# A change to a kernel

A Trainium2 kernel in Tile. Each change is traced through the code before it is run; then its result is given, and at the end why.

## The kernel

This version passes the check below. Parts that the changes do not touch are left out, as marked.

~~~python
from contextlib import ExitStack
import math
import concourse.bass as bass
import concourse.tile as tile
from concourse import mybir
from concourse.masks import make_identity
from concourse._compat import with_exitstack
F32 = mybir.dt.float32
F32R = mybir.dt.float32r
I32 = mybir.dt.int32
BF16 = mybir.dt.bfloat16
AF = mybir.ActivationFunctionType
ALU = mybir.AluOpType
P = 128
EG = 3
class EdgePlan:
    def __init__(self, n_nodes, n_tiles, n_free, nb):
# ... lines 18 to 21 left out
        self.window = []
        for j in range(n_tiles):
            lo = max((n for n in range(n_nodes) if edge_of(n, 1) <= j * P), default=0)
            hi = min((n for n in range(n_nodes) if edge_of(n, -1) > j * P + P - 1), default=n_nodes)
# ... lines 26 to 28 left out
        self.first = [b * P - (self.gap if b > 1 else 0) for b in range(nb)]
        self.size = [P - (self.gap if b == 1 else 0) for b in range(nb)]
        inner = [j for j in range(n_tiles) if set(self.blocks_of(j)) <= set(range(1, nb - 1))]
        self.group0, self.groups = inner[0], len(inner) // EG
        for j in range(self.group0, self.group0 + EG * self.groups, EG):
            self.window[j:j + EG] = [(self.window[j][0], self.window[j + EG - 1][1])] * EG
        self.s1, self.s8 = round(P / per_node), round(8 * P / per_node)
        starts = [self.s8 * (j // 8) + self.s1 * (j % 8) for j in range(n_tiles)]
        self.base = min(w[0] - s for w, s in zip(self.window, starts))
        self.width = max(w[1] - s for w, s in zip(self.window, starts)) - self.base
        self.starts = [s + self.base for s in starts]
        self.blocks = [self.blocks_of(j) for j in range(n_tiles)]
        self.window = [(self.row(lo), self.row(hi - 1) + 1) for lo, hi in self.window]
    def blocks_of(self, j):
        lo, hi = self.window[j]
        return list(range(self.row(lo) // P, self.row(hi - 1) // P + 1))
    def row(self, node):
        return node + (self.gap if node >= self.gap_at else 0)
class Plan:
# ... lines 48 to 50 left out
    def __init__(self, buffers):
        self.buffers, self.ops = dict(buffers), []
    def op(self, engine, us, fn, after=(), take=(), give=(), lag=0.08, rank=None, order=False):
        o = Plan.Op()
        o.engine, o.us, o.fn, o.take, o.give, o.lag, o.rank = engine, us, fn, list(take), list(give), lag, rank
        if engine == "PE":
            o.lag = max(lag, Plan.BEHIND)
        o.after = [(a, a.us if order and a.engine == engine else a.us + (0.0 if a.engine == engine == "PE" else a.lag))
                   for a in after if a is not None]
        o.n, o.at, o.nexts = len(self.ops), None, []
        for a, _ in o.after:
            a.nexts.append(o)
        self.ops.append(o)
        return o
    def emit(self):
        for o in reversed(self.ops):
            o.tail = o.us + o.lag + max((b.tail for b in o.nexts), default=0.0)
        order = self.times()
        for o in order:
            if o.fn:
                o.fn()
    def times(self):
        left, order, t = list(self.ops), [], 0.0
        free, buffers, back = {"POOL": 0.5}, dict(self.buffers), []
        key = lambda o: (o.rank if o.rank else (4, -o.tail), o.n)
        while left:
# ... lines 77 to 80 left out
            for o in left:
                if free.get(o.engine, 0.0) > t + 1e-6 or any(buffers[k] < o.take.count(k) for k in o.take):
                    continue
                if any(a.at is None or a.at + d > t + 1e-6 for a, d in o.after):
                    continue
                if o.engine not in can or key(o) < key(can[o.engine]):
                    can[o.engine] = o
            for o in can.values():
                if any(buffers[k] < o.take.count(k) for k in o.take):
                    continue
                o.at = t
                for k in o.take:
                    buffers[k] -= 1
                back += [(t + o.us + o.lag, k) for k in o.give]
                free[o.engine] = t + o.us
                left.remove(o)
                order.append(o)
            if not can:
                times = [e[0] for e in back] + list(free.values())
                times += [max(a.at + d for a, d in o.after) for o in left
                          if o.after and all(a.at is not None for a, _ in o.after)]
                t = min(x for x in times if x > t + 1e-6)
        return order
@with_exitstack
def gnn_layer(ctx, tc, x, edges, edge_groups, w_self, w_rel, w_ffn1, w_ffn2, rows_in, bf1_in, out, n_edges):
    nc = tc.nc
    N, D = out.shape
    R = w_rel.shape[0]
    F = w_ffn1.shape[1]
    NT = edges.shape[2]
    NB = -(-N // P)
    NP = NB * P
    KD = D // P
    KF = F // P
# ... lines 115 to 117 left out
    NC = R * NB
    HOTS = 4
    OUTER = (0, NB - 1)
    tiles_of = {b: [j for j in range(NT) if plan[j] == [b]] for b in OUTER}
    outer = [(b, tiles_of[b][0], len(tiles_of[b])) for b in OUTER]
    def window(b, j):
        return max(ep.window[j][0], b * P), min(ep.window[j][1], (b + 1) * P)
    PE, DVE, ACT = mybir.EngineType.PE, mybir.EngineType.DVE, mybir.EngineType.Activation
    const = ctx.enter_context(tc.tile_pool(name="const", bufs=1))
    work = ctx.enter_context(tc.tile_pool(name="work", bufs=2))
    dram = ctx.enter_context(tc.tile_pool(name="dram", bufs=1, space=bass.MemoryType.DRAM))
# ... lines 129 to 134 stand in the diff
    brel_bc = early.tile([P, R * D], F32, name="brel_bc")
    rows = const.tile([P, 6 * D], F32, name="rows")
    ed = const.tile([P, 4, NT], I32, name="ed")
    ws_sb = const.tile([P, KD, D], F32, name="ws_sb")
    bf1 = const.tile([P, KF], F32, name="bf1")
    w1_sb = const.tile([P, KD, F], F32, name="w1_sb")
    w2_sb = const.tile([P, KF, D], F32, name="w2_sb")
    def load_x(b0, b1):
        nc.sync.dma_start(xs[:, b0:b1, :], x[ep.first[b0]:ep.first[b0] + (b1 - b0) * P, :].rearrange("(b p) d -> p b d", p=P))
    def load_wr(r, ks=((0, KD),)):
        wr_sb.setdefault(r, None)
        if wr_sb[r] is None:
            wr_sb[r] = early.tile([P, KD, D], F32, tag="wr", name=f"wr_{r}", bufs=2)
        for k0, k1 in ks:
            nc.sync.dma_start(wr_sb[r][:, k0:k1, :],
                              w_rel[r, k0 * P:k1 * P, :].rearrange("(k p) n -> p k n", p=P))
    wr_sb = {}
    def load_rows(to, n0, n1):
        nc.sync.dma_start(to, bass.AP(tensor=rows_in.tensor, offset=rows_in.offset + n0,
                                      ap=[[0, P], [1, n1 - n0]]))
# ... lines 155 to 186 left out
    GROUP0, GROUPS = ep.group0, ep.groups
    INNER = NB - len(OUTER)
# ... lines 189 to 198 left out
    before = const.tile([P, P], F32, name="before")
# ... lines 200 to 224 left out
    def turn(in_, name, n=KD):
        p = ps.tile([P, KD, P], F32, tag="ps", name=f"tp_{name}")
# ... lines 227 to 229 left out
    def transposed(dest, in_, name):
        n = dest.shape[1]
        nc.scalar.copy(dest, turn(in_, name, n)[:, :n, :])
    z = const.tile([P, NB, D], F32, name="z")
    hT = [const.tile([P, KD, P], F32, tag="T", name=f"hT_{b}", bufs=NB) for b in range(NB)]
# ... lines 235 to 251 left out
    KEPT = 5
    kept = {}
    def table_rows(r, i, between=None):
        p = ps.tile([P, D], F32, tag="ps", name=f"pt_{r}_{i}")
        for k in range(KD):
            if k == KD // 2 and between:
                between()
            nc.tensor.matmul(p, hT[i][:, k, :], wr_sb[r][:, k, :],
                             start=(k == 0), stop=(k == KD - 1))
        c = r * NB + i
# ... lines 262 to 268 stand in the diff
        nc.sync.dma_start(table[row0:row0 + P, :], m)
    def self_part(i):
        p = []
        def half_of(k0):
            if k0 == 0:
                p.append(ps.tile([P, D], F32, tag="ps", name=f"pz_{i}"))
            for k in range(k0, k0 + KD // 2):
                nc.tensor.matmul(p[0], hT[i][:, k, :], ws_sb[:, k, :],
                                 start=(k == 0), stop=(k == KD - 1))
        def added():
            nc.vector.scalar_tensor_tensor(z[:, i, :], p[0], rx[:, i, 1:2], z[:, i, :],
                                           op0=ALU.mult, op1=ALU.add)
        return (lambda: half_of(0)), (lambda: half_of(KD // 2)), added
# ... lines 282 to 285 left out
    node_i = early.tile([P, 2, NT], I32, name="node_i")
    shift = early.tile([P, 2, NT], F32, name="shift")
    n_out = const.tile([1, 1], I32, name="n_out")
    lim = early.tile([P, 4, NT], F32, name="lim")
    limits = []
    for j in range(NT):
        b0, b1 = plan[j][0], plan[j][-1]
        limits.append(window(b0, j) if b0 == b1 and b0 in OUTER else (b0 * P, (b1 + 1) * P))
# ... lines 294 to 301 left out
    def count_outside():
# ... lines 303 to 308 left out
        def total():
            pcnt = ps.tile([P, D], F32, tag="ps", name="pcnt")
# ... lines 311 to 314 left out
    NE = sum(n for _, _, n in outer)
    GW = D // NC
    outer_tiles = [(b, j) for b, j0, n in outer for j in range(j0, j0 + n)]
    bank_of = []
    for b, j in outer_tiles:
        lo, hi = window(b, j)
        if not bank_of or bank_of[-1][0] != b or hi - bank_of[-1][1] > GW:
            bank_of.append([b, lo, hi])
# ... lines 323 to 334 stand in the diff
        nc.vector.tensor_scalar(shift, fl[:, 0:2, :], float(ep.gap_at), float(ep.gap), op0=ALU.is_ge, op1=ALU.mult)
        nc.vector.tensor_add(fl[:, 0:2, :], fl[:, 0:2, :], shift)
        nc.vector.tensor_copy(node_i, fl[:, 0:2, :])
        k = 0
        for b, j0, n in outer:
# ... lines 340 to 342 left out
            nc.vector.tensor_scalar(key[:, 2, to], lim[:, 0, at], float(b * P), None, op0=ALU.max)
            nc.vector.tensor_sub(key[:, 2, to], dst_f[:, at], key[:, 2, to])
            nc.vector.tensor_copy(w2[:, 0, to], wgt[:, at])
            nc.vector.tensor_sub(w2[:, 1, to], wgt[:, at], w2[:, 0, to].bitcast(F32))
            k += n
        nc.vector.tensor_copy(key[:, 0:2, :], ki)
        k = 0
        for _, j0, n in outer:
            to, at = slice(k, k + n), slice(j0, j0 + n)
            nc.vector.scalar_tensor_tensor(key[:, 1, to], typ_f[:, at], float(NB), key[:, 1, to],
                                           op0=ALU.mult, op1=ALU.add)
# ... lines 354 to 422 stand in the diff
    nc.gpsimd.iota(starts, pattern=[[ep.s8, -(-NT // 8)], [ep.s1, 8]], base=ep.base, channel_multiplier=0,
                   allow_small_or_imprecise_dtypes=True)
    dst_mod = const.tile([P, NT], F32, name="dst_mod")
    def degree_columns():
        nc.vector.tensor_sub(lim[:, 2, :], dst_f, starts.rearrange("p a b -> p (a b)")[:, :NT])
        nc.vector.tensor_sub(lim[:, 2, :], lim[:, 2, :], shift[:, 1, :])
        rel = early.tile([P, NT], BF16, name="rel")
# ... lines 430 to 444 left out
    def group_columns():
        first = grouped(dst_f)[:, :, 0:1].to_broadcast([P, GROUPS, EG - 1])
        nc.vector.scalar_tensor_tensor(wgt_g, grouped(dst_f)[:, :, 1:], 0.0, first, op0=ALU.add, op1=ALU.not_equal,
                                       accum_out=x_missing)
        nc.vector.tensor_tensor(wgt_g, grouped(dst_f)[:, :, 1:], first, op=ALU.is_equal)
# ... lines 450 to 454 left out
    def degree_hots(j0, nj, rel, row_w, w3):
        oc = early.tile([P, nj, W], BF16, tag="oc", name=f"oc_{j0}", bufs=len(chunks))
        nc.vector.tensor_tensor(oc, rel[:, j0:j0 + nj].unsqueeze(2).to_broadcast([P, nj, W]),
                                row_w.unsqueeze(1).to_broadcast([P, nj, W]), op=ALU.is_equal)
        return j0, nj, oc, w3
    pdeg = {}
    def degree_sums(j0, nj, oc, w3):
        for j in range(j0, j0 + nj):
            s = ep.starts[j]
            lo, hi = max(s, 0), min(s + W, NP)
            for q in range(lo // D, (hi - 1) // D + 1):
                a, z_ = max(lo, q * D), min(hi, (q + 1) * D)
                if q not in pdeg:
                    pool, tag = (ps_one, "one") if q == 0 else (ps, "ps")
                    pdeg[q] = pool.tile([P, D], F32, tag=tag, name=f"pdeg_{q}")
                    nc.tensor.matmul(pdeg[q][:4, :], zeros[:, :4], zeros, start=True, stop=False)
                last = j == NT - 1 or ep.starts[j + 1] >= (q + 1) * D
                nc.tensor.matmul(pdeg[q][:4, a - q * D:z_ - q * D], w3[:, j, :], oc[:, j - j0, a - s:z_ - s],
                                 start=False, stop=last)
    dg = const.tile([4, NP], F32, name="dg")
    counts = const.tile([P, NB - 1], F32, name="counts")
    def first_edges():
        first = ps.tile([P, D], F32, tag="ps", name="first_edges")
        nc.tensor.matmul(first[:, :INNER], before, counts[:, 1:], start=True, stop=False)
        for k in range(INNER):
            nc.tensor.matmul(first[:, k:INNER], all_ones, counts[:, :INNER - k], start=False, stop=(k == INNER - 1))
        near = 1.5 * 2.0 ** 23
        g = xw[:, 1, :]
        nc.vector.tensor_scalar(g, first[:, :INNER], -(GROUP0 * P + (EG - 1) / 2), 1.0 / EG, op0=ALU.add, op1=ALU.mult)
# ... lines 484 to 491 left out
    def first_columns():
# ... lines 493 to 498 left out
        nc.vector.tensor_tensor(x_on, x_cols[:, :, 1:, 1], of_node.unsqueeze(2).to_broadcast([P, INNER, EG - 1]),
                                op=ALU.is_equal)
        nc.vector.tensor_tensor(xw[:, 2, :], x_cols[:, :, 0, 1], of_node, op=ALU.not_equal)
        nc.vector.tensor_mul(x_on, x_on, xw[:, 2, :].unsqueeze(2).to_broadcast([P, INNER, EG - 1]))
# ... lines 503 to 505 left out
        nc.vector.tensor_mul(x_on, x_on, rdeg[:, 1:NB - 1].unsqueeze(2).to_broadcast([P, INNER, EG - 1]))
    def degree_end():
# ... lines 508 to 510 left out
        def spread_rows():
            pr = ps.tile([P, D], F32, tag="ps", name="pr")
            for b in range(NB):
                nc.tensor.transpose(pr[:, 4 * b:4 * b + 4], dg[:, ep.first[b]:ep.first[b] + P], ident[:4, :4])
            sums = pr[:, :4 * NB].rearrange("p (b k) -> p b k", k=4)
            nc.vector.memset(counts, 0.0)
            for b in range(NB - 2):
                n = ep.size[b]
                nc.vector.tensor_copy(counts[:n, b:b + 1], sums[:n, b, 3:4])
            nc.vector.tensor_copy(counts[:, NB - 2:NB - 1], sums[:, NB - 2, 3:4])
            nc.vector.reduce_sum(rdeg, sums[:, :, 0:3], axis=mybir.AxisListType.X)
            nc.vector.tensor_scalar(rdeg, rdeg, 1.0, None, op0=ALU.max)
            nc.vector.reciprocal(rdeg, rdeg)
        return spread_rows
    def rsqrt_steps(box, first):
# ... lines 526 to 536 left out
        return [("r0", "DVE", 0.36, guess, [first])] + [
            (f"r{i + 1}", "DVE", 0.40, lambda three=three: improve(three), [f"r{i}"])
            for i, three in enumerate((3.0, 12.0, 768.0))]
    def first_norm(zi, name, got, pool_pow=False):
# ... lines 541 to 545 left out
        def centred():
            got["a"] = edge.tile([P, D], F32, tag="ow", name=f"za_{name}", bufs=OW)
            nc.vector.scalar_tensor_tensor(got["a"], zi, got["mean"], g1_bc, op0=ALU.subtract, op1=ALU.mult)
        def scaled():
            got["x1"] = edge.tile([P, D], F32, tag="ow", name=f"x1_{name}", bufs=OW)
# ... lines 551 to 555 left out
        return [("st", "DVE", 0.68, stats_, []), ("mean", "DVE", 0.36, mean_, ["st"])] + rs + [
            ("a", "DVE", 0.70, centred, ["mean"]), ("x1", "DVE", 0.72, scaled, ["a", "r3"]),
            ("bias", "DVE", 0.66, bias, ["x1"])]
    def root_steps(box, first):
        def root():
            nc.scalar.activation(box["t"][:, 1:2], box["t"][:, 0:1], AF.Sqrt)
        def improve():
            v, y, a = (box["t"][:, j:j + 1] for j in range(3))
# ... lines 564 to 566 left out
        return [("root", "ACT", 0.25, root, [first]), ("r3", "DVE", 0.55, improve, ["root", "a"])]
    def feed_forward(x1T_b, box, members, name, halves=False):
# ... lines 569 to 571 left out
        def up(f):
            pu = pus[f] = ps.tile([P, D], F32, tag="ps", name=f"pu_{name}_{f}")
# ... lines 574 to 576 left out
        def act(f):
            nc.scalar.activation(box["gT"][:, f, :nn], pus[f][:, :nn], AF.Gelu, bias=bf1[:, f:f + 1])
        def down(i):
            at, zi, xi, store = members[i]
            n = at.stop - at.start
            cols = [slice(*c) for c in zip(cuts, cuts[1:])] if halves else [slice(0, D)]
            po, got = {}, {}
            def part(h, f0, f1):
                c = cols[h]
                w = c.stop - c.start
                if f0 == 0:
                    po[h] = ps.tile([P, D], F32, tag="ps", name=f"po_{name}_{i}_{h}")
                for f in range(f0, f1):
                    nc.tensor.matmul(po[h][:n, :w], box["gT"][:, f, at], w2_sb[:, f, c],
                                     start=(f == 0), stop=(f == KF - 1))
            def summed(h):
                c = cols[h]
                if h == 0:
                    got["y"] = edge.tile([P, D], F32, tag="ow", name=f"y_{name}_{i}", bufs=OW)
                    got["st"] = work.tile([P, 2, 6], F32, tag="bn", name=f"st_y{name}_{i}", bufs=HOTS)
# ... lines 597 to 601 left out
            def mean_():
                got["mean"], got["t"] = aggregate(got["st"][:, :len(cols), :], f"y{name}_{i}")
            def centred():
                got["a"] = edge.tile([P, D], F32, tag="ow", name=f"ya_{name}_{i}", bufs=OW)
# ... lines 606 to 613 left out
            parts = [(h, f, f + n_f, n_f * 0.87 * (cols[h].stop - cols[h].start) / D, lambda h=h, f=f: part(h, f, f + n_f))
                     for h in range(len(cols)) for f in range(0, KF, n_f)]
            norm = []
            for h in range(len(cols)):
                w = (cols[h].stop - cols[h].start) / D
                norm.append((f"y{h}", "DVE", 0.66 * w + (0.5 if n < P else 0.0), lambda h=h: summed(h),
                             [f"po{h}", "z"] + ([f"y{h - 1}"] if h else [])))
                norm.append((f"st{h}", "DVE", 0.70 * w, lambda h=h: stats_(h), [f"y{h}"]))
            norm.append(("mean", "DVE", 0.36, mean_, [f"st{h}" for h in range(len(cols))]))
            norm += [] if halves else rsqrt_steps(got, "mean")
            norm.append(("a", "DVE", 0.70, centred, ["mean"]))
            norm += root_steps(got, "mean") if halves else []
            norm.append(("scaled", "DVE", 0.72, scaled, ["a", "r3"]))
            norm.append(("stored", "SP", 0.0, None, ["scaled"]))
            return parts, norm
        return [(lambda f=f: up(f), lambda f=f: act(f)) for f in range(KF)], [down(i) for i in range(len(members))]
    def store_block(b, o, c):
        n, at = ep.size[b], ep.first[b]
        whole = n if n == P else n // 16 * 16
        nc.sync.dma_start(out[at:at + whole, c], o[:whole, c])
        if whole < n:
# ... lines 635 to 647 stand in the diff
    LA = 3
    CH = 2
# ... lines 650 to 657 stand in the diff
        stats = x_stats(0)
        def next_norm(i):
            nonlocal stats
            if i < NB:
                pre_norm(i, stats)
            if i + 1 < NB:
                stats = x_stats(i + 1)
        warm = ps_one.tile([P, D], F32, tag="one", name="warm")
        for _ in range(WARM):
            nc.tensor.matmul(warm, zeros[:, :P], zeros, start=True, stop=True)
        next_norm(0)
        hots, hots_1, hots_2, made = [], [], [], 0
# ... lines 670 to 673 left out
        for r in range(R):
            for i in range(NB):
                def next_transposed():
                    transposed(hT[i + 1], z[:, i + 1, :], f"h{i + 1}")
                    next_norm(i + 2)
                table_rows(r, i, next_transposed if r == 0 and i + 1 < NB else None)
                for made_ in hots_2:
                    outer_sums(*made_)
# ... lines 682 to 690 stand in the diff
                    edge_columns()
                    cols = degree_columns()
                    group_columns()
                if r == 3:
                    nc.vector.scalar_tensor_tensor(z[:, i, :], z[:, i, :], rx[:, i, 1:2], bself_bc,
# ... lines 696 to 700 left out
                if r >= 2 and i > 0 and made < len(chunks):
                    hots.append(degree_hots(*chunks[made], *cols))
# ... lines 703 to 706 left out
        for made_ in hots_2 + hots_1:
            outer_sums(*made_)
        for made_ in hots:
            degree_sums(*made_)
        spread_rows = degree_end()
    early_stack.close()
    edge = ctx.enter_context(tc.tile_pool(name="edge", bufs=3))
    of_sum = {}
    for j in range(NT):
        if len(plan[j]) > 1 or plan[j][0] not in OUTER:
# ... lines 717 to 735 stand in the diff
        s = op("PE", 1.735, second, after=[s], give=["T"], lag=0.25, rank=rank)
        own[b] = op("DVE", 0.68, added, after=[s], give=["ps"], rank=(0.6,) if b in OUTER else None)
    acc = {}
    adds = {b: [] for b in range(NB)}
    def gather(j, ms):
        ms[j] = edge.tile([P, D], F32, tag="ms", name=f"ms_{j}", bufs=MS)
        nc.gpsimd.indirect_dma_start(
            out=ms[j], out_offset=None, in_=table[:, :],
            in_offset=bass.IndirectOffsetOnAxis(ap=row_i[:, j:j + 1], axis=0))
    def first_row(j, ms, box):
        box["sum"] = edge.tile([P, D], F32, tag="es", name=f"es_{j}", bufs=ES)
        nc.vector.tensor_scalar(box["sum"], ms[j], wgt[:, j:j + 1], None, op0=ALU.mult)
    def row_added(j, ms, box):
        k, q = divmod(j - GROUP0, EG)
        nc.vector.scalar_tensor_tensor(box["sum"], ms[j], wgt_g[:, k, q - 1:q], box["sum"], op0=ALU.mult, op1=ALU.add)
    def edge_hots(bs, units, ohs):
        ng, j = len(units), units[0][0]
        ohs[0] = edge.tile([P, G, P], F32, tag="oh", name=f"oh_{j}", bufs=OHS)
# ... lines 754 to 758 left out
        nc.vector.tensor_tensor(
            ohs[0][:, :ng, :], d.unsqueeze(2).to_broadcast([P, ng, P]),
            row.unsqueeze(1).to_broadcast([P, ng, P]), op=ALU.is_equal)
    def edge_sum(bs, k, q, last, ohs, box):
        if k == 0:
            acc[bs] = ps_acc.tile([P, D], F32, tag="acc", name=f"acc{bs[0]}_{len(bs)}")
        nc.tensor.matmul(acc[bs], ohs[0][:, q, :], box["sum"], start=(k == 0), stop=last)
    def add_first(b, q, ms):
        nc.vector.scalar_tensor_tensor(z[:, b, :], ms[-b, q], x_on[:, b - 1, q:q + 1], z[:, b, :], op0=ALU.mult, op1=ALU.add)
    def gather_first(b, q, ms):
        ms[-b, q] = edge.tile([P, D], F32, tag="ms", name=f"ms_first{b}_{q}", bufs=MS)
        nc.gpsimd.indirect_dma_start(
            out=ms[-b, q], out_offset=None, in_=table[:, :],
            in_offset=bass.IndirectOffsetOnAxis(ap=x_row[:, b - 1, q:q + 1], axis=0))
    def add_to(b, of, rows_):
        nc.vector.scalar_tensor_tensor(z[rows_, b, :], of()[rows_, :], rdeg[rows_, b:b + 1], z[rows_, b, :],
                                       op0=ALU.mult, op1=ALU.add)
# ... lines 776 to 782 stand in the diff
        for j in tiles:
            if GROUP0 <= j < GROUP0 + EG * GROUPS and (j - GROUP0) % EG:
                units[-1].append(j)
            else:
                units.append([j])
        m, k0 = None, 0
        for b in range(1, NB - 1):
            if bs == ((b, b + 1) if b < NB - 2 else (b,)):
                for q in range(EG - 1):
                    g_last = op("POOL", GATHER, lambda b=b, q=q: gather_first(b, q, ms), after=[g_last, first_ready],
                                take=["ms"], lag=LAND, order=True, rank=(0, n))
                    adds[b].append(op("DVE", 0.75, lambda b=b, q=q: add_first(b, q, ms), after=[g_last, spread],
                                      give=["ms"], lag=SLACK, rank=(0.3, n)))
        for k, unit in enumerate(units):
            box, needs, got = {}, [], []
            rank = (0, n)
            if k == k0 or (k - k0) % G == 0 or len(unit) != len(units[k - 1]):
                k0 = k
                some = [u for u in units[k:k + G] if len(u) == len(unit)]
                ohs = [None]
                hots_op = op("DVE", 0.17 * len(some) + 0.03, lambda bs=bs, some=some, ohs=ohs: edge_hots(bs, some, ohs),
                             after=[g_before], take=["oh"], rank=(0.5, n))
# ... lines 805 to 811 stand in the diff
                got.append(g_last)
                n += 1
            h = None
            for q, (j, g) in enumerate(zip(unit, got)):
                if q == 0:
                    h = op("DVE", 0.43, lambda j=j, box=box: first_row(j, ms, box), after=[g], take=["es"], give=["ms"],
                           lag=SLACK, rank=rank)
                else:
                    h = op("DVE", 0.75, lambda j=j, box=box: row_added(j, ms, box), after=[g, h], give=["ms"],
                           lag=SLACK, rank=rank)
            end = unit is units[-1]
            m = op("PE", 0.87, lambda bs=bs, k=k, q=k - k0, end=end, ohs=ohs, box=box: edge_sum(bs, k, q, end, ohs, box),
                   after=[h, hots_op, m], take=["acc"] if k == 0 else [],
                   give=["es"] + (["oh"] if unit is some[-1] else []), lag=0.25, rank=rank)
        for q, b in enumerate(bs):
            half_ = slice(0, P) if len(bs) == 1 else slice(H, P) if q == 0 else slice(0, H)
            m = op("DVE", 0.72, lambda b=b, bs=bs, half_=half_: add_to(b, lambda: acc[bs], half_),
                   after=[m, spread], give=["acc"] if b == bs[-1] else [], rank=(0.3, n))
            adds[b].append(m)
    def chunk_load(c, n):
        t = edge.tile([P, CH, D], F32, tag="tr", name=f"tr_{c}", bufs=LA)
        kept.update({c + k: t[:, k, :] for k in range(n)})
        nc.sync.dma_start(t[:, :n, :], table[c * P:(c + n) * P, :].rearrange("(k p) d -> p k d", p=P))
    def chunk_sum(b, c, first, last):
# ... lines 836 to 859 stand in the diff
    sums_done = {}
    x1T = {}
    def copy_turned(p, b):
        x1T[b] = const.tile([P, KD, P], F32, tag="T", name=f"x1T_{b}", bufs=NB)
        nc.scalar.copy(x1T[b], p[0])
    for b in range(NB):
        got, dep = {}, adds[b]
        steps = first_norm(z[:, b, :], b, got, pool_pow=(b == inner[-1]))
        made = {}
        for name, eng, us, fn, needs in steps:
            made[name] = op(eng, us, fn, after=[made[a] for a in needs] if needs else dep + [own[b]],
                            lag=1.0 if name == "x1" and b != inner[-1] else 0.08, take=["ow"] * (2 if name in ("a", "x1") else 0),
                            give=["ow"] * {"x1": 2, "bias": 1}.get(name, 0),
                            rank=(0.4,) if b in OUTER and name != "bias" else None)
        p = [None]
        t = op("PE", 0.46, lambda got=got, p=p, b=b: p.__setitem__(0, turn(got["x1"], f"x1_{b}")),
               after=[made["x1"]], take=["ps"], give=["ow"], rank=(1,))
        turned[b] = op("ACT", 0.62, lambda p=p, b=b: copy_turned(p, b), after=[t], take=["T"], give=["ps"], rank=None)
# ... lines 878 to 880 left out
    for blocks in together:
        members, n = [], 0
        last = blocks == together[-1]
        for b in blocks:
            nb_ = ep.size[b]
            members.append((slice(n, n + nb_), z[:, b, :], xs[:, b, :], lambda o, c, b=b: store_block(b, o, c)))
            n += nb_
        box = {}
        def new_gT(box=box, name=blocks[0]):
            box["gT"] = edge.tile([P, KF, P], F32, tag="gT", name=f"gT_{name}", bufs=GT)
        ups, downs = feed_forward(lambda b=blocks[0]: x1T[b], box, members, blocks[0], halves=last)
        gel = []
        for f, (up, act) in enumerate(ups):
            d_last = op("PE", 1.66 if len(blocks) > 1 else 0.89,
                        (lambda up=up, new_gT=new_gT: (new_gT(), up())) if f == 0 else up,
                        after=[turned[b] for b in blocks] + [d_last], take=["ps"] + (["gT"] * 2 if f == 0 else []),
                        give=["T"] if f == KF - 1 else [], rank=None)
            gel.append(op("ACT", 0.46 if len(blocks) > 1 else 0.37, act, after=[d_last], give=["ps"], rank=None))
        if last:
            turned_g2 = [op("DVE", 0.4, lambda: nc.vector.tensor_scalar(g2_bc, g2_bc, -RS / 2, None, op0=ALU.mult),
                            after=turned_g2),
                         op("ACT", 1.5, lambda: nc.scalar.activation(root_of, ones, AF.Sqrt), after=gel)]
        for i, (parts, norm) in enumerate(downs):
            made, d = {}, d_last
            behind = down_last
            for h, f0, f1, us, fn in parts:
                d = op("PE", us, fn, after=gel[f0:f1] + [d, behind], take=["ps"] if f0 == 0 else [],
                       give=["gT"] * (2 // len(downs)) if f1 == KF and h == parts[-1][0] else [], rank=None)
                made[f"po{h}"] = down_last = d
            made["z"] = sums_done[blocks[i]]
            for name, eng, us, fn, needs in norm:
                made[name] = op(eng, us, fn, after=[made[a] for a in needs] + (turned_g2 if last and name == "mean" else []),
                                take=["ow"] * (2 if name in ("y0", "a") else 0),
                                give=["ps"] if name[0] == "y" else ["ow"] * 4 if name == "stored" else [], rank=None)
            if not last:
                turned_g2.append(made["a"])
    with tc.manual_schedule(engines={PE, DVE, ACT, mybir.EngineType.Pool, mybir.EngineType.SP}):
        todo.emit()
    with tc.If(at_["outside"] > 0):
# ... lines 920 to 924 left out
        with tc.For_i(0, NT, 1) as j:
# ... lines 926 to 930 left out
            gm = edge.tile([P, D], F32, tag="ow", name="gm", bufs=OW)
# ... lines 932 to 934 left out
            go = edge.tile([P, NP], F32, tag="gT", name="go", bufs=GT)
            nc.vector.tensor_scalar(go, node_row, gw[:, 0:1], gw[:, 1:2],
                                    op0=ALU.is_equal, op1=ALU.mult)
            pd = ps.tile([P, D], F32, tag="ps", name="pd")
            for b in range(NB):
                pg = ps_one.tile([P, D], F32, tag="one", name=f"pg{b}")
# ... lines 941 to 946 left out
        with tc.For_i(0, NB, 1) as b:
            xb = edge.tile([P, D], F32, tag="ms", name="xb", bufs=MS)
# ... lines 949 to 953 left out
            zb = edge.tile([P, D], F32, tag="ms", name="zb", bufs=MS)
            nc.vector.tensor_scalar(zb, xb, mean, 0.0, op0=ALU.subtract, op1=ALU.max)
            nc.vector.tensor_add(xb, xb, b2_bc)
            hT_ = const.tile([P, KD, P], F32, tag="T", name="hT_again", bufs=NB)
            transposed(hT_, zb, "h_again")
            pz = ps.tile([P, D], F32, tag="ps", name="pz_again")
# ... lines 960 to 965 left out
            ext = edge.tile([P, D], F32, tag="ms", name="ext", bufs=MS)
# ... lines 967 to 969 left out
            for _, _, _, step, _ in first_norm(zb, "again", got):
                step()
            x1T_ = const.tile([P, KD, P], F32, tag="T", name="x1T_again", bufs=NB)
            transposed(x1T_, got["x1"], "x1_again")
            box = {"gT": edge.tile([P, KF, P], F32, tag="gT", name="gT_again", bufs=GT)}
            ups, downs = feed_forward(
                lambda: x1T_, box,
# ... lines 977 to 980 left out
            for parts, norm in downs:
                for *_, step in parts:
                    step()
                for _, _, _, step, _ in norm:
                    if step:
                        step()
_WS = ["L0_gnn_W_self", "L0_gnn_W_rel", "L0_gnn_W_ffn1", "L0_gnn_W_ffn2"]
_ROWS = ["L0_gnn_b_rel", "L0_gnn_b_self", "L0_gnn_ln1_g", "L0_gnn_ln1_b", "L0_gnn_ln2_g",
         "L0_gnn_ln2_b", "L0_gnn_b_ffn2"]
_OUTS = [((625, 512), "float32")]
def kernel(**inputs):
# ... lines 992 to 998 stand in the diff
    nt = -(-n_edges // P)
    def tiled(v, fill):
        v = _np.concatenate([v, _np.full(nt * P - n_edges, fill, v.dtype)])
        v = v.reshape(nt, P).copy()
        at = slice(ep.group0, ep.group0 + EG * ep.groups)
        v[at] = v[at].reshape(ep.groups, P, EG).transpose(0, 2, 1).reshape(EG * ep.groups, P)
        return v.T
# ... lines 1006 to 1010 left out
    fields = fields[ep.group0 * P:(ep.group0 + EG * ep.groups) * P].reshape(ep.groups * P, 4 * EG)
# ... lines 1012 to 1017 left out
    bf1 = _np.ascontiguousarray(a["L0_gnn_b_ffn1"].reshape(-1, P).T)
    arrays, args = {}, []
    for name, v in [("x", x), ("edges", edges), ("edge_groups", edge_groups), *((k, a[k]) for k in _WS), ("rows", rows), ("bf1", bf1)]:
        arrays[f"in_{name}_dram"] = v
        args.append(nc.dram_tensor(f"in_{name}_dram", v.shape, mybir.dt.from_np(v.dtype), kind="ExternalInput").ap())
    for i, (shape, dtype) in enumerate(_OUTS):
        dt = mybir.dt.from_np(_np.dtype(dtype))
        args.append(nc.dram_tensor(f"out_{i}_dram", shape, dt, kind="ExternalOutput").ap())
# ... lines 1026 to 1029 left out
~~~

## The check

Each version is built for the chip and then run in the instruction-level simulator with its race detector on. The run must end, and the outputs must be finite and agree with the reference within bounds. A version can fail by a data race, a semaphore race, a deadlock, NaN or inf, wrong values, a read of memory that it has not written, or a refusal by the build. The simulator fills memory that was never written with NaN and refuses most reads of bytes that still belong to an earlier tile. Tile gives a tile its slot at its first write; tiles of one tag take their slots in the order in which the code first writes them, while other ready work may be reordered; a deadlock over slots is found when the kernel is built.

## Change 1, to the kernel above

~~~diff
--- before.py
+++ after.py
@@ -129,6 +129,7 @@
     ps = ctx.enter_context(tc.tile_pool(name="ps", bufs=4, space=bass.MemoryType.PSUM))
     ps_acc = ctx.enter_context(tc.tile_pool(name="ps_acc", bufs=2, space=bass.MemoryType.PSUM))
     ps_one = ctx.enter_context(tc.tile_pool(name="ps_one", bufs=2, space=bass.MemoryType.PSUM))
+    mid = ctx.enter_context(tc.tile_pool(name="mid", bufs=1))
     early_stack = ctx.enter_context(ExitStack())
     early = early_stack.enter_context(tc.tile_pool(name="early", bufs=1))
     xs = const.tile([P, NB, D], F32, name="xs")
@@ -262,7 +263,7 @@
         if c >= NC - KEPT:
             m = kept[c] = const.tile([P, D], F32, name=f"m_{c}")
         else:
-            m = early.tile([P, D], F32, tag="msg", name=f"m_{c}", bufs=2)
+            m = early.tile([P, D], F32, tag="msg", name=f"m_{c}", bufs=3)
         nc.vector.scalar_tensor_tensor(m, p, rx[:, i, 1:2], brel_bc[:, r * D:(r + 1) * D],
                                        op0=ALU.mult, op1=ALU.add)
         row0 = r * NP + i * P
@@ -323,12 +324,12 @@
         else:
             bank_of.append(bank_of[-1])
             bank_of[-1][2] = hi
-    key = early.tile([P, 3, NE], F32, name="key")
+    key = mid.tile([P, 3, NE], F32, name="key")
     sums_w = {}
-    key_row = early.tile([P, GW * NC], F32, name="key_row")
+    key_row = mid.tile([P, GW * NC], F32, name="key_row")
     nc.gpsimd.iota(key_row, pattern=[[1, GW * NC]], base=0, channel_multiplier=0,
                    allow_small_or_imprecise_dtypes=True)
-    w2 = early.tile([P, 2, NE], F32R, name="w2")
+    w2 = mid.tile([P, 2, NE], F32R, name="w2")
     def outer_columns():
         ki = key[:, 0:2, :].bitcast(I32)
         nc.vector.tensor_copy(fl, ed[:, 0:3, :])
@@ -354,69 +355,83 @@
             k += n
         nc.vector.scalar_tensor_tensor(key[:, 1, :], key[:, 2, :], float(NC), key[:, 1, :],
                                        op0=ALU.mult, op1=ALU.add)
-    bank = []
+    bank = {}
     def empty_bank(k):
         b, n0, n1 = bank_of[k]
-        p, t = bank[-1], early.tile([P, D], F32, tag="sum", name=f"sum_{b}_{n0}", bufs=3)
-        if b not in sums_w:
+        p, t = bank[b, n0], mid.tile([P, D], F32, tag="sum", name=f"sum_{b}_{n0}", bufs=SUM)
+        starts_ = b not in sums_w
+        if starts_:
             sums_w[b] = const.tile([P, NC, P], F32, name=f"sums_w{b}")
-            for a, e in ((0, n0 - b * P), (max(bk[2] for bk in bank_of if bk[0] == b) - b * P, P)):
-                for a_ in range(a, e, GW):
-                    n = min(GW, e - a_)
-                    nc.scalar.activation(sums_w[b][:, :, a_:a_ + n], key_row[:, :NC * n].rearrange(
-                        "p (c n) -> p c n", c=NC), AF.Copy, scale=0.0)
             both = n0
         else:
             m0, both, t_ = sums[-1]
-            nc.vector.tensor_add(t[:, :(both - n0) * NC], p[:, :(both - n0) * NC],
-                                 t_[:, (n0 - m0) * NC:(both - m0) * NC])
         sums.append((n0, n1, t))
-        if n1 > both:
-            nc.scalar.copy(t[:, (both - n0) * NC:(n1 - n0) * NC], p[:, (both - n0) * NC:(n1 - n0) * NC])
         end = bank_of[k + 1][1] if k + 1 < NE and bank_of[k + 1][0] == b else n1
-        nc.scalar.copy(sums_w[b][:, :, n0 - b * P:end - b * P].rearrange("p c n -> p n c"),
-                       t[:, :(end - n0) * NC].rearrange("p (n c) -> p n c", c=NC))
+        def added():
+            if not starts_:
+                nc.vector.tensor_add(t[:, :(both - n0) * NC], p[:, :(both - n0) * NC],
+                                     t_[:, (n0 - m0) * NC:(both - m0) * NC])
+        def copied():
+            if starts_:
+                for a, e in ((0, n0 - b * P), (max(bk[2] for bk in bank_of if bk[0] == b) - b * P, P)):
+                    for a_ in range(a, e, GW):
+                        n = min(GW, e - a_)
+                        nc.scalar.activation(sums_w[b][:, :, a_:a_ + n], key_row[:, :NC * n].rearrange(
+                            "p (c n) -> p c n", c=NC), AF.Copy, scale=0.0)
+            if n1 > both:
+                nc.scalar.copy(t[:, (both - n0) * NC:(n1 - n0) * NC], p[:, (both - n0) * NC:(n1 - n0) * NC])
+            nc.scalar.copy(sums_w[b][:, :, n0 - b * P:end - b * P].rearrange("p c n -> p n c"),
+                           t[:, :(end - n0) * NC].rearrange("p (n c) -> p n c", c=NC))
+        return added, copied
     sums = []
     def first_of_bank(k):
         return k == 0 or bank_of[k - 1] is not bank_of[k]
     OD_W = max(window(b, j)[1] - window(b, j)[0] for k, (b, j) in enumerate(outer_tiles) if not first_of_bank(k))
-    def outer_hots(k0, n):
-        oh = early.tile([P, 2, P], F32, tag="os", name=f"os_{k0}", bufs=2)
-        ohw = early.tile([P, 2, 2, P], F32R, tag="ohw", name=f"ohw_{k0}", bufs=OH)
-        nc.vector.tensor_tensor(oh[:, :n, :], key[:, 0, k0:k0 + n].unsqueeze(2).to_broadcast([P, n, P]),
+    def node_hots(k0, n, box):
+        box["oh"] = mid.tile([P, 2, P], F32, tag="os", name=f"os_{k0}", bufs=2)
+        nc.vector.tensor_tensor(box["oh"][:, :n, :], key[:, 0, k0:k0 + n].unsqueeze(2).to_broadcast([P, n, P]),
                                 node_row[:, :P].unsqueeze(1).to_broadcast([P, n, P]), op=ALU.is_equal)
-        ows = []
         for k in range(k0, k0 + n):
             b, j = outer_tiles[k]
             lo, hi = window(b, j)
             if first_of_bank(k):
                 hi = bank_of[k][2]
-            for part in range(2):
-                nc.scalar.activation(ohw[:, k - k0, part, :], oh[:, k - k0, :], AF.Copy,
-                                     scale=w2[:, part, k:k + 1].bitcast(F32))
-            if first_of_bank(k):
-                ow = early.tile([P, GW * NC], F32R, tag="od1", name=f"od_{k}", bufs=3)
+                ow = mid.tile([P, GW * NC], F32R, tag="od1", name=f"od_{k}", bufs=OD1)
             else:
-                ow = early.tile([P, OD_W * NC], F32R, tag="od", name=f"od_{k}", bufs=OD)
+                ow = mid.tile([P, OD_W * NC], F32R, tag="od", name=f"od_{k}", bufs=OD)
             nc.vector.tensor_scalar(ow[:, :(hi - lo) * NC], key_row[:, :(hi - lo) * NC], key[:, 1, k:k + 1],
                                     None, op0=ALU.is_equal)
-            ows.append(ow)
-        return k0, n, ohw, ows
-    def outer_sums(k0, n, ohw, ows):
-        for k, ow in zip(range(k0, k0 + n), ows):
-            _, n0, n1 = bank_of[k]
-            lo, hi = window(*outer_tiles[k])
-            last = k + 1 == NE or first_of_bank(k + 1)
-            if first_of_bank(k):
-                pool, tag = (ps_one, "one") if len(bank) % 3 == 2 else (ps_acc, "acc")
-                bank.append(pool.tile([P, D], F32, tag=tag, name=f"bank_{k}"))
+            box[k] = ow
+    def weighted_hots(k0, n, box):
+        box["ohw"] = mid.tile([P, 2, 2, P], F32R, tag="ohw", name=f"ohw_{k0}", bufs=OH)
+        for k in range(k0, k0 + n):
             for part in range(2):
-                start = part == 0 and first_of_bank(k)
-                end = n1 if start else hi
-                nc.tensor.matmul(bank[-1][:, (lo - n0) * NC:(end - n0) * NC], ohw[:, k - k0, part, :],
-                                 ow[:, :(end - lo) * NC], start=start, stop=(last and part == 1))
-            if last:
-                empty_bank(k)
+                nc.scalar.activation(box["ohw"][:, k - k0, part, :], box["oh"][:, k - k0, :], AF.Copy,
+                                     scale=w2[:, part, k:k + 1].bitcast(F32))
+    def last_of_bank(k):
+        return k + 1 == NE or first_of_bank(k + 1)
+    def outer_sum(k, k0, box, place):
+        b, n0, n1 = bank_of[k]
+        lo, hi = window(*outer_tiles[k])
+        if first_of_bank(k):
+            pool, tag = place()
+            bank[b, n0] = pool.tile([P, D], F32, tag=tag, name=f"bank_{k}")
+        for part in range(2):
+            start = part == 0 and first_of_bank(k)
+            end = n1 if start else hi
+            nc.tensor.matmul(bank[b, n0][:, (lo - n0) * NC:(end - n0) * NC], box["ohw"][:, k - k0, part, :],
+                             box[k][:, :(end - lo) * NC], start=start, stop=(last_of_bank(k) and part == 1))
+    def outer_hots(k0, n):
+        box = {}
+        node_hots(k0, n, box)
+        weighted_hots(k0, n, box)
+        return k0, n, box
+    def outer_sums(k0, n, box):
+        for k in range(k0, k0 + n):
+            outer_sum(k, k0, box, lambda: (ps_one, "one") if len(bank) % 3 == 2 else (ps_acc, "acc"))
+            if last_of_bank(k):
+                for step in empty_bank(k):
+                    step()
     rdeg = const.tile([P, NB], F32, name="rdeg")
     W = ep.width
     starts = early.tile([P, -(-NT // 8), 8], F32, name="starts")
@@ -635,13 +650,15 @@
             nc.scalar.dma_start(out[at + whole:at + n, c], o[whole:n, c])
     DG = 27
     MS = 6
-    OD = 5
-    OH = 4
+    OD = 4
+    OD1 = 2
+    OH = 3
+    SUM = 3
     WARM = 8
-    ES = 12
+    ES = 8
     LAND = 3.0
-    OHS = 5
-    OW = 6
+    OHS = 3
+    OW = 5
     GT = 2
     GATHER = 1.3
     SLACK = 1.2
@@ -650,8 +667,9 @@
     chunks = [(j0, min(DG, NT - j0)) for j0 in range(0, NT, DG)]
     groups, k = [], 0
     for _, _, n in outer:
-        groups += [(k + a, min(2, n - a)) for a in range(0, n, 2)]
+        groups.append([(k + a, min(2, n - a)) for a in range(0, n, 2)])
         k += n
+    groups, later_groups = groups
     with tc.manual_schedule(engines={PE, DVE, ACT, mybir.EngineType.Pool}):
         nc.scalar.activation(gelu_of, ones, AF.Gelu)
         group_constants()
@@ -682,9 +700,8 @@
                 hots_2, hots_1 = hots_1, []
                 if (r, i) == (0, 2):
                     outer_columns()
-                for _ in range(2):
-                    if (r, i) >= (0, 3) and groups:
-                        hots_1.append(outer_hots(*groups.pop(0)))
+                if (r, i) >= (0, 3) and groups:
+                    hots_1.append(outer_hots(*groups.pop(0)))
                 if (r, i) == (0, NB - 1):
                     set_limits(1)
                 if (r, i) == (2, 0):
@@ -717,19 +734,19 @@
             of_sum.setdefault(tuple(plan[j]), []).append(j)
     order_of = sorted(of_sum, key=lambda bs: (not set(bs) & set(OUTER), -bs[0] if set(bs) & set(OUTER) else bs))
     inner = [b for b in range(NB) if b not in OUTER]
-    together = [[OUTER[1]], [OUTER[0]]] + [[b] for b in inner]
+    together = [[OUTER[0]], [OUTER[1]]] + [[b] for b in inner]
     G = 4
-    todo = Plan(dict(ms=MS, es=ES, oh=OHS, tr=LA, ps=4, acc=2, one=2, ow=2 * OW, gT=2 * GT, T=0))
+    todo = Plan(dict(ms=MS, es=ES, oh=OHS, tr=LA, ps=4, acc=2, one=2, ow=2 * OW, gT=2 * GT, T=0, os=2, ohw=OH, od=OD, od1=OD1))
     op = todo.op
     at_ = {}
-    turned_down = op("PE", 0.4, lambda: at_.update(spread=spread_rows()), rank=(2, 0.5), take=["ps"])
-    spread = op("DVE", 1.2, None, after=[turned_down], give=["ps"], rank=(0.6,))
-    first_at = op("PE", 0.6, first_edges, after=[spread], take=["ps"], rank=(2, 0.6))
-    first_at = op("DVE", 0.6, None, after=[first_at], give=["ps"], rank=(0.6,))
+    turned_down = op("PE", 0.4, lambda: at_.update(spread=spread_rows()), rank=(0.01,), take=["ps"])
+    spread = op("DVE", 1.2, None, after=[turned_down], give=["ps"], rank=(0.01,))
+    first_at = op("PE", 0.6, first_edges, after=[spread], take=["ps"], rank=(0.01,))
+    first_at = op("DVE", 0.6, None, after=[first_at], give=["ps"], rank=(0.01,))
     def read_outside():
         at_["outside"] = nc.values_load(n_out[0:1, 0:1], min_val=0, max_val=4 * P * NT)
     own = {}
-    for n, b in enumerate((OUTER[1], OUTER[0], *inner)):
+    for n, b in enumerate((OUTER[0], OUTER[1], *inner)):
         first, second, added = self_part(b)
         rank = (2, 0.1 * n) if n < len(OUTER) else (5, n)
         s = op("PE", 1.735, first, take=["ps"], rank=rank)
@@ -776,7 +793,7 @@
     H = P // 2
     ms = {}
     g_last, g_before, n, first_ready = None, None, 0, None
-    AT_FIRST = 12
+    AT_FIRST = 20
     for bs in order_of:
         tiles = of_sum[bs]
         units = []
@@ -805,7 +822,7 @@
             for j in unit:
                 if n == AT_FIRST:
                     g_last = op("POOL", 3.6, load_first_edges, after=[g_last, first_at], lag=3.0, order=True, rank=rank)
-                    first_ready = op("DVE", 2.4, first_columns, after=[g_last], rank=(0.55,))
+                    first_ready = op("DVE", 2.4, first_columns, after=[g_last], rank=(0.2,))
                 g_before = g_last
                 g_last = op("POOL", GATHER, lambda j=j: gather(j, ms), after=[g_last], take=["ms"], lag=LAND, order=True,
                             rank=rank)
@@ -836,24 +853,43 @@
         if first:
             acc[b,] = ps_one.tile([P, D], F32, tag="one", name=f"acc{b}")
         nc.tensor.matmul(acc[b,], sums_w[b][:, c, :], kept[c], start=first, stop=last)
+    banked, before_, held = [], None, {}
+    for i, (k0, n_) in enumerate(later_groups):
+        box = {}
+        rank = (0.55, i)
+        big = sum(first_of_bank(k) for k in range(k0, k0 + n_))
+        h = op("DVE", 0.1 + 0.15 * n_ + 0.40 * n_, lambda k0=k0, n_=n_, box=box: node_hots(k0, n_, box),
+               take=["os"] + ["od1"] * big + ["od"] * (n_ - big), rank=rank)
+        h = op("ACT", 0.78 * n_, lambda k0=k0, n_=n_, box=box: weighted_hots(k0, n_, box), after=[h], take=["ohw"],
+               give=["os"], rank=(3, i))
+        for k in range(k0, k0 + n_):
+            first, last = first_of_bank(k), last_of_bank(k)
+            before_ = op("PE", 0.34, lambda k=k, k0=k0, box=box: outer_sum(k, k0, box, lambda: (ps, "ps")),
+                         after=[h, before_], take=["ps"] if first else [],
+                         give=["od1" if first else "od"] + (["ohw"] if k == k0 + n_ - 1 else []), lag=0.25, rank=(2, 1 + 0.01 * i))
+            if last:
+                steps = {}
+                e = op("DVE", 0.38, lambda k=k, steps=steps: (steps.update(zip("ac", empty_bank(k))), steps["a"]()),
+                       after=[before_], rank=(0.5, i))
+                banked.append(op("ACT", 1.05, lambda steps=steps: steps["c"](), after=[e], give=["ps"], rank=(2, i)))
     m, ld, t, here = {b: None for b in OUTER}, None, None, {}
     stay = list(range(NC - KEPT, NC))
-    for i, (b, c) in enumerate([(OUTER[1], c) for c in stay] + [(b, c) for c in range(NC - KEPT) for b in OUTER[::-1]]
-                               + [(OUTER[0], c) for c in stay]):
+    for i, (b, c) in enumerate([(OUTER[0], c) for c in stay] + [(b, c) for c in range(NC - KEPT) for b in OUTER]
+                               + [(OUTER[1], c) for c in stay]):
         if c not in here and c not in stay:
             n = min(CH, NC - KEPT - c)
             ld = op("SP", 0.3, lambda c=c, n=n: chunk_load(c, n), after=[ld], take=["tr"], lag=6.2, order=True,
                     rank=(0, i))
             here.update({c + k: ld for k in range(n)})
-        first, last = m[b] is None, c == (NC - KEPT - 1 if b == OUTER[1] else NC - 1)
+        first, last = m[b] is None, c == (NC - KEPT - 1 if b == OUTER[0] else NC - 1)
         m[b] = op("PE", 0.87, lambda b=b, c=c, first=first, last=last: chunk_sum(b, c, first, last),
-                  after=[m[b], here.get(c)], take=["one"] if first else [],
-                  give=["tr"] if b == OUTER[0] and c in here and (c % CH == CH - 1 or c == NC - KEPT - 1) else [], lag=0.25, rank=(2, 2 + 0.01 * i))
+                  after=[m[b], here.get(c), *(banked if b == OUTER[1] else [])], take=["one"] if first else [],
+                  give=["tr"] if b == OUTER[1] and c in here and (c % CH == CH - 1 or c == NC - KEPT - 1) else [], lag=0.25, rank=(2, 2 + 0.01 * i))
         if i == 8:
             t = op("PE", 0.1, lambda: total_outside(), after=[m[b], first_ready], take=["ps"], give=["ps"], lag=2.0, rank=(2, 2.085))
         if i == 16:
             op("PE", 0.1, read_outside, after=[t, m[b]], rank=(2, 2.165))
-    for b in (OUTER[1], OUTER[0]):
+    for b in OUTER:
         adds[b].append(op("DVE", 0.72, lambda b=b: add_to(b, lambda: acc[b,], slice(0, P)),
                           after=[m[b], spread], give=["one"], rank=(0.4,)))
     turned = {}
@@ -992,7 +1028,7 @@
     import numpy as _np
     import concourse.bacc as _bacc
     from concourse.bass_utils import run_bass_kernel_spmd as _run
-    nc = _bacc.Bacc("TRN2", target_bir_lowering=False, num_devices=1)
+    nc = _bacc.Bacc("TRN2", target_bir_lowering=False, num_devices=1, dynamic_dma_scratch_size=4096)
     a = {k: _np.ascontiguousarray(v) for k, v in inputs.items()}
     n_nodes = a["x"].shape[0]
     n_edges = a["src"].shape[0]
~~~

### Trace

1. The diff in order.
- Pool `mid` (SBUF) opens before `early`.
- Tag `msg` goes from 2 to 3 slots.
- `key`, `key_row` and `w2` move from `early` to `mid`.
- `bank` becomes a dict keyed `(b, n0)`. `empty_bank` now returns `added` (DVE) and `copied` (ACT). `outer_hots` splits into `node_hots` and `weighted_hots`; `outer_sums` splits into `outer_sum` calls with a chosen PSUM tag.
- OD 5→4, od1 3→2, OH 4→3, ES 12→8, OHS 5→3, OW 6→5, new SUM=3.
- `groups` becomes one list per outer block, and only the first is used early, one group per step.
- `together`, `own` and the chunk order are swapped; ranks change; AT_FIRST 12→20.
- A new Plan loop runs block 4's hots, sums, `added` and `copied`, using `ps` banks.
- The DMA scratch becomes 4096.

2. Does `groups, later_groups = groups` unpack? N = 625 gives NB = 5 and OUTER = (0, 4). `outer` has two entries, and the loop appends one list for each. The list is read before the rebinding, so two lists unpack. No group straddles the blocks, since each list is made from one `n`.

3. Are all early groups consumed? One is popped per `(r, i)` from (0, 3). Pending ones are flushed by `for made_ in hots_2 + hots_1`. `r == 3` occurs, so at least 17 steps exist. The number of block 0 groups depends on left-out lines. Block 4 begins with a new bank, because `bank_of[-1][0] != b`, so its first matmul has `start=True`.

4. Do late accesses touch a closed pool? `node_hots` reads `key`, `key_row` and `node_row`; `weighted_hots` reads `w2`. The first two and `w2` are in `mid`, which outlives `early_stack.close()`. `node_row` is still used by the final conditional code, so it too lives past that point. `outer_columns` at (0, 2) writes `key` and `w2` for all of NE. The `lim` and `fl` columns are consumed there, before the close.

5. Are the PSUM banks sound? The late `place` returns `(ps, "ps")`. The Plan takes `ps` at `first_of_bank` and gives it from the ACT copy. The first matmul covers `end = n1`, so it initialises the whole used range; the others accumulate in their own bank. The Trainium skill's PSUM page says `first_mm` clears the bits of a whole bank on the quadrants written, and only one group lives in each of these tiles. Closed by one tile per bank.

6. Does `chunk_sum` for block 4 read a complete `sums_w[4]`? Its `after` contains `*(banked if b == OUTER[1] else [])`, and every `copied` op is in `banked`. So all zero fills and copies are emitted earlier. For the chunks, block 0 goes first, block 4 gives `tr` on each second chunk, and the kept chunks for block 4 are last. `here.get(c)` is None for kept ones. This closes.

7. The two halves of `empty_bank` need more care. `added` for a bank after the first of its block reads
`t_[:, (n0 - m0) * NC:(both - m0) * NC]`,
with `m0, both, t_ = sums[-1]`, that is, the previous bank's range and tile. Who writes those columns? For the first bank of block 4, `starts_` is true: `added` does nothing, and `both = n0`. Its `t` is written only by `nc.scalar.copy(t[:, (both - n0) * NC:...` inside `copied`. For later banks, the tail `both..n1` is also written only by `copied`.

8. What orders `copied` of bank 1 before `added` of bank 2? The ops are
`e = op("DVE", 0.38, ..., after=[before_], rank=(0.5, i))` and
`banked.append(op("ACT", 1.05, ..., after=[e], give=["ps"], rank=(2, i)))`.
`e` of bank 2 waits only on the PE chain `before_`. The ACT op is in `banked`, which only `chunk_sum` consumes. No edge links them. Tile tracks dependencies in the order of emission, and `emit` calls `o.fn()` in planned time order. So if the plan places `e` of bank 2 first, the read is traced before the write and nothing repairs it. In the old code all of `empty_bank` ran in one call.

9. Can the planned times still put `copied` first? PE begins with the self parts at ranks (2, 0) and (2, 0.1): four halves of 1.735, about 6.9 us, plus 0.4 and 0.6 for the two rank 0.01 ops. All precede rank (2, 1 + ...). Meanwhile DVE takes about 1.2 us and ACT 1.56 us for each group of two, so roughly 1.2 + 3 × 1.56 = 5.9 us would fill all three `ohw`, if the `od1` and `od` buffers suffice. A backlog of up to six tiles may therefore wait for PE, unless higher-ranked DVE work slows it.

10. Bank lengths depend on left-out plan lines. The buffers `od1` = 2 and `od` = 4 for six tiles suggest about three tiles per bank; take three as an example. PE then runs tiles 0 to 5 at 0.34 us each. Let tile 1's release be time 0.
- Group 3 needs an `od1` and an `od`, free at 0, so `node_hots` may hold DVE from 0 to 1.2.
- `e` of bank 1 is ready at 0.34, starts at 1.2, and `copied` is ready at 1.66.
- ACT starts group 3's `weighted_hots` at 1.28 and is busy to 2.84, so `copied` of bank 1 starts at 2.84.
- Tile 5 releases at 1.36, so `e` of bank 2 starts on DVE at 1.58.
The bank 2 read is thus planned about 1.26 us before the write of its operand.

11. Does something else save it? Rank (2, i) puts `copied` ahead of hots on ACT only when both are ready; a running op is not preempted. DVE work of rank below 0.5, such as `first_row` and `row_added`, or an `edge_sum` on PE could delay `e` of bank 2. It could do so by chance, and no line requires it. With a free ACT the copy needs only 0.46 us after `e` starts, so longer banks may pass. A single-tile bank would fail even then, as `e` of bank 2 could follow at 0.38.

12. What would the early read see? The first bank's `t` has had no write at all, so it holds no written bytes and, by the rule on first writes, no slot yet. A later bank's `t` has its head written by `added` and its tail unwritten. Either way it is a read of memory never written, rather than a data race, since the write is traced later.

13. Remaining places. `sums` order is kept: the PE chain and the ranks (0.5, i) order the `e` ops. `sum` with 3 slots: bank 4's tile reuses bank 1's, whose readers are `added` of bank 2 and `copied` of bank 1. The space total cannot be formed, because R, NE and the window widths are left out; the edge tags shrink by 8 + 4 + 2 KiB, and the scratch is reduced. The Trainium skill does not say whether 4096 suffices for the 128-row gathers.

14. Forecast: the leading fault is the missing edge from `copied` of one bank to `added` of the next, met as a read of a `sum` tile not yet written. It depends on bank lengths and planned times, but the startup backlog makes it likely. Space and scratch size come behind it, with no line against them. If the version passes, the riskiest access is `t_` in `added`, saved only by the plan's timing.

Verdict before the run: it reads memory that it has not written, or goes out of bounds (chance of passing: 42 in 100).

### Result

The version read memory that it had not written, or went out of bounds.

~~~text
RuntimeError: Attempt to read data for sbuf tensor sum_4_520_1314 (id: 226) accessed memory that's potentially conflicting with
  - sum_0_31_640 (line 361, id: 117)
  - sum_0_68_764 (line 361, id: 145)
  - sum_0_98_879 (line 361, id: 169)
~~~

## Trying a fix

Steps 7, 8 and 12 found this: `sum_4_520` is a block 4 `sum` tile read through `t_` in `added` before the previous bank's `copied` was emitted. The three `sum_0` tiles are earlier `sum` tiles. A repair needs an edge from that ACT op to the next bank's `e`.

~~~diff
--- before.py
+++ after.py
@@ -871,5 +871,5 @@
                 steps = {}
                 e = op("DVE", 0.38, lambda k=k, steps=steps: (steps.update(zip("ac", empty_bank(k))), steps["a"]()),
-                       after=[before_], rank=(0.5, i))
+                       after=[before_, *banked[-1:]], rank=(0.5, i))
                 banked.append(op("ACT", 1.05, lambda steps=steps: steps["c"](), after=[e], give=["ps"], rank=(2, i)))
     m, ld, t, here = {b: None for b in OUTER}, None, None, {}
~~~

`banked[-1:]` is empty for the first bank and afterwards names the previous `copied`, so `emit` traces each write of `t_` before its read. The edges point only backwards, so the plan gains no cycle, though `ps` banks are held longer. The scratch of 4096 and AT_FIRST = 20, which must still come before the first `gather_first`, remain the risks that the first fault may have hidden. Chance of passing: 77 in 100.

The patched version passed the check.

The pass confirms that the missing order from `copied` to the next bank's `added` was the fault, and that the change builds and runs once it is there; the patched version was not run on a chip. The patch cures the order. In the planned times it also keeps `added` from overlapping the previous bank's `sums_w` copy, which that add does not need; the plan's edge itself sets only the order in which the functions are called. Moving the tail copy of `t` into the first step would be another place to mend.

## Why change 1 failed

`emit` calls the functions in planned order, and Tile derives dependencies from the order in which accesses are traced, so every read must be emitted after the write of its bytes: both in one call, or in two steps whose order the plan guarantees, as an edge or a chain of edges does. Before the change `empty_bank` issued the add and both copies in one call, which gave that order without an edge.

A chip would be harmed (not run): the add would take bytes other than the previous bank's sums.

The trace in hindsight. Step 8 decided it with "No edge links them"; step 7 had named the sole writer. The recount of steps 9 and 10 holds: 4 × 1.735 = 6.94, 1.2 + 3 × 1.56 = 5.88, and 2.84 − 1.58 = 1.26. Step 10's three tiles per bank was an assumption over left-out lines, so its timing is an example. The failing run settles that the plan did produce an early read; whether that tile belonged to the first bank of block 4 or to a later one, the left-out lines hide. The patched version passed with the space and the 4096 scratch as the change set them, so step 13's doubts on both did not come true in the check.

To carry over. When one function that writes and then hands on a tile is split into separately scheduled steps, check that each later step reading that tile is sure to be emitted after the step that now writes it, by an edge or a chain of edges for example, and not only after the work that fed the first half.
